# A change to a kernel

A Trainium2 kernel in raw Bass. Each change is traced through the code before it is run; then its result is given, and at the end why.

## The inputs

From the reference program:

~~~python
kernel_name = 'mk_xattn_ffn_d1_seqx_r4_17b2b6'
~~~

The reference program's inputs, by name, type and shape:

~~~text
x: float32 [1, 2048, 256]
ctx_1024: float32 [1, 1601, 256]
L0_xattn_w1: float32 [256, 1024]
L0_xattn_b1: float32 [1024]
L0_xattn_w2: float32 [1024, 256]
L0_xattn_b2: float32 [256]
L0_xattn_g1: float32 [256]
L0_xattn_beta1: float32 [256]
L0_xattn_g2: float32 [256]
L0_xattn_beta2: float32 [256]
L0_xattn_g3: float32 [256]
L0_xattn_beta3: float32 [256]
L0_ffn_wg: float32 [8, 256]
L0_ffn_w1: float32 [8, 512, 256]
L0_ffn_w3: float32 [8, 512, 256]
L0_ffn_w2: float32 [8, 256, 512]
~~~

## The kernel

This version passes the check below. Parts that the changes do not touch are left out, as marked.

~~~python
import numpy as np
import concourse.bass as bass
from concourse import mybir
from contextlib import ExitStack
F32, F16, U32, I32 = mybir.dt.float32, mybir.dt.float16, mybir.dt.uint32, mybir.dt.int32
ALU = mybir.AluOpType
ACT = mybir.ActivationFunctionType
X = mybir.AxisListType.X
P = 128
S, D = 2048, 256
L = 1601
DFF = 1024
# ... lines 13 to 42 left out
def xattn_ffn_moe(nc, x, z, zT, w1, w2, wgT, we, b1, rows, out):
    with ExitStack() as ctx:
# ... lines 45 to 174 left out
        before = inside(qst, 7 * NJ, [P, NJ], U32)
# ... lines 176 to 195 left out
        def hot_tiles(p):
            n = PHASES[p][2] - PHASES[p][1]
            return ph[:, 6144:6144 + pairs_of(p) * n].rearrange("p (k n) -> p k n", n=n)
        def spread(p):
            n = PHASES[p][2] - PHASES[p][1]
            home = ph[:, 6848:7424] if p < 2 else xin[:].rearrange("p q m d -> p (q m d)").bitcast(F16)
            return home[:, :pairs_of(p) * 3 * n].rearrange("p (k a n) -> p k a n", a=3, n=n)
        ps = [ctx.enter_context(nc.psum_tensor(f"ps{n}", [P, CH], F32)) for n in range(8)]
        C_CH = -(-L // CH)
        CW = [CH] * (C_CH - 1) + [L - CH * (C_CH - 1)]
        psT = ps[4:6]
        psO = ps[6:8]
        psQ = ps[2:4]
        acc = ps[4:8]
        p16 = probT[:, 1].rearrange("p a t c -> p (a t c)").rearrange("p (s a c) -> p s a c", s=4, a=2)
        names = """vec_in b1_in x_pair x_in0 x_in1 x_in2 x_in3 consts fill_made z_in0 z_in1 z_in2 z_in3 stage_in0 stage_in1 st_hi st_lo
            l0_stat l0_agg l0_var l0_rstd l0_nrm l0_vhi l0_vlo l0_tr l0_hi l0_lo
            s_scores s_exp s_lo s_pv s_rinv s_u s_stat s_agg s_var s_rstd s_nrm s_gam s_y
            c_scores c_cmax c_nmax c_bias c_exp c_lo c_t00 c_t01 c_t02 c_t10 c_t11 c_t12 c_pv c_rsum c_rinv c_u c_stat c_agg c_var
            c_rstd c_nrm c_gam c_y c_qtr c_qhi c_qlo c_q0 c_q1
            f_ytr f_yhi f_ylo f_up f_hi f_lo f_dn f_down f_xb
            n_yb n_u n_stat n_agg n_var n_rstd n_nrm n_gam n_cen n_x1 x2_in0 x2_in1
            m_stat m_agg m_var m_rstd m_h m_hhi m_hlo h_tr h_cp h_half r_logit r_lg r_rk r_used r_dl r_exp r_val r_cho r_rank r_run
            h_out x1_out fill_out r_count r_tab r_next r_made r_listed r_list chain links_p
            e_x0 e_x1 e_x2 e_x3 e_a0 e_a1 e_a2 e_a3 e_xtr e_xcp e_up e_sil e_act e_ahi e_alo e_down e_y
            e_add0 e_add1 e_add2 e_add3 e_ltr e_lcp""".split()
        sm = {n: sem(n) for n in names}
        SLOTS = 4
        def slot_of(q, n, r=P):
            return stage[:r, q, :n] if q < 2 else prob[:r, 1, (q - 2) * PW:(q - 2) * PW + n]
        def wide(n, a=None):
            return (lambda q: slot_of(q, n)) if a is None else \
                   (lambda q: slot_of(q, n).rearrange("p (a n) -> p a n", a=a))
        pieces = []
        for t in range(0, NZ - 1, 2):
            pieces.append((z[t * P:(t + 2) * P, :].rearrange("(a p) d -> p a d", p=P), wide(2 * D, 2),
                           zs[:, 0, t:t + 2, :], zs[:, 1, t:t + 2, :], 1.0))
        pieces.append((z[(NZ - 1) * P:L, :], lambda q: slot_of(q, D, ZR), zs[:ZR, 0, NZ - 1, :],
                       zs[:ZR, 1, NZ - 1, :], 1.0))
        for k in range(KD):
            for a, b in ((0, L // 2), (L // 2, L)):
                pieces.append((zT[k * P:(k + 1) * P, a:b], wide(b - a), zTs[:, 0, k, a:b], zTs[:, 1, k, a:b], 1.0))
        N_Z = len(pieces)
        for k in range(KD):
            for a in range(0, DFF, CH):
                pieces.append((w1[k * P:(k + 1) * P, a:a + CH], wide(CH), w1s[:, 0, k, a:a + CH],
                               w1s[:, 1, k, a:a + CH], WS))
        for k in range(0, KF, 2):
            pieces.append((w2[k * P:(k + 2) * P, :].rearrange("(a p) d -> p a d", p=P), wide(2 * D, 2),
                           w2s[:, 0, k:k + 2, :], w2s[:, 1, k:k + 2, :], WS))
        pieces.append((wgT.rearrange("(k p) e -> p k e", p=P), wide(KD * NE, KD), wgs[:, 0], wgs[:, 1], WS))
        def expert_piece(n):
            return (we[n, :, :] if isinstance(n, int) else we[bass.ds(n, 1), :, :].rearrange("a p c -> p (a c)"),
                    wide(CH), ew[:, n, 0, :], ew[:, n, 1, :], WS)
        N_SELF = 2 * NT - 4
        first = 2 * NP
        for n in range(first, first + N_SELF - len(pieces)):
            pieces.append(expert_piece(n))
        second = n + 1
        assert first >= FREE0
        assert second - 1 + NT - 1 < FREE1
        rest = list(range(second + NT - 1, NE * NP))
        def wait(eng, name, n):
            eng.wait_ge(sm[name], n)
        def self_load(sp, g):
            if g >= SLOTS:
                wait(sp, "st_lo", g - SLOTS + 1)
            sp.dma_start(pieces[g][1](g % SLOTS), pieces[g][0]).then_inc(sm[f"z_in{g % SLOTS}"], 16)
        def self_hi(act_, g):
            wait(act_, f"z_in{g % SLOTS}", 16 * (g // SLOTS + 1))
            nc.scalar.activation(pieces[g][2], pieces[g][1](g % SLOTS), ACT.Copy, scale=pieces[g][4]
                                 ).then_inc(sm["st_hi"], 1)
        def split_load(sp, piece, g, q):
            sp.wait_ge(sm["st_lo"], g - 1)
            sp.dma_start(piece[1](q), piece[0]).then_inc(sm[f"stage_in{q}"], 16)
        def split_hi(act_, piece, g, q):
            act_.wait_ge(sm[f"stage_in{q}"], 8 * (g - (N_SELF + q)) + 16)
            nc.scalar.activation(piece[2], piece[1](q), ACT.Copy, scale=piece[4]).then_inc(sm["st_hi"], 1)
        def split_lo(dve, piece, g, q):
            dve.wait_ge(sm["st_hi"], g + 1)
# ... lines 276 to 283 stand in the diff
        def step_from(i):
            return sum(STEP_PIECES[:i]) + sum(len(CHUNK_PIECES[u]) for t, u in FIRST.items() if t < i)
        def chunk_from(u):
            return sum(STEP_PIECES[:4 * u + 6]) + sum(len(CHUNK_PIECES[b]) for b in range(u))
        def split_step(fn, eng, i):
            for m in range(step_from(i), step_from(i) + STEP_PIECES[i]):
                split_cross(fn, eng, m)
        def split_chunk(fn, eng, u, f):
            if f in CHUNK_PIECES[u]:
                split_cross(fn, eng, chunk_from(u) + CHUNK_PIECES[u].index(f))
        G_FF = N_SELF + len(cross)
        in_zT = -(-(z0 + 2 * NZ * D) // (2 * CH))
        rest = [n for n in rest if n >= in_zT] + [n for n in rest if n < in_zT]
        R_ZT = NE * NP - in_zT
        REST_AT = {3: {0: 1, 1: 2, 2: 3, 3: 4, 5: 5, 6: 6, 7: 7}, 4: {1: 8, 3: 9, 5: 10, 6: 11, 7: 12}}
        assert len(rest) == 13
        PLACES = 10
        def rest_place(m):
            n = m % PLACES
            if n < 4:
                return prob[:, 0, n * CH:(n + 1) * CH], f"z_in{n}", 16 * (N_SELF // SLOTS + m // PLACES + 1)
            if n < 6:
                q = (G_FF + n) % 2
                return stage[:, q, :CH], f"stage_in{q}", 16 * ((G_FF - N_SELF + 1 - q) // 2 + 1)
            return prob[:, 1, (n - 6) * CH:(n - 5) * CH], f"x_in{n - 6}", 32
        def rest_load(sp, m):
            n = m % PLACES
            if m >= PLACES:
                wait(sp, "st_lo", G_FF + m - PLACES + 1)
            elif 4 <= n < 6:
                wait(sp, "st_lo", G_FF + n - 5)
            else:
                wait(sp, "f_up", 3 * KF)
                for p in range(len(TURNS)):
                    sp.wait_ge(sm[f"c_t{n // 6}{p}"], 16 * (NT // 2))
            place, name, _ = rest_place(m)
            sp.dma_start(place, expert_piece(rest[m])[0]).then_inc(sm[name], 16)
        def rest_hi(act_, m):
            piece = expert_piece(rest[m])
            place, name, count = rest_place(m)
            wait(act_, name, count)
            nc.scalar.activation(piece[2], place, ACT.Copy, scale=piece[4]).then_inc(sm["st_hi"], 1)
        def rest_lo(dve, m):
            piece = expert_piece(rest[m])
            wait(dve, "st_hi", G_FF + m + 1)
            nc.vector.scalar_tensor_tensor(piece[3], rest_place(m)[0], piece[4], piece[2], ALU.mult,
                                           ALU.subtract).then_inc(sm["st_lo"], 1)
        def bridge_dve():
            nc.vector.memset(bridge[:, 0:1], 0.0)
        def bridge_pool(col):
            nc.gpsimd.tensor_tensor(bridge[:, col:col + 1], expo[:, 0:1], expo[:, 0:1], ALU.mult)
        UNITS = ((0, 0, TB), (1, 0, TB), (2, 0, TB), (3, 0, 2), (3, 2, 2))
        AFTER = {5: 0, 9: 1, 13: 2, NT - 1: 3}
        AFTER_OF = {u: i for i, u in AFTER.items()}
        FIRST = {5: 0, 9: 1, 13: 2}
        FIRST_OUT = (8, 12)
        X_AT = ((), (0,), (1,), (2,), (3,), (4,), (5,), (6,), (7,), (8,), (9,), (10,), (11, 12, 13), (14, 15), ())
        def cols(u):
            return slice(0, UNITS[u][2] * P)
        GROUPS = []
        for j in range(NB):
            for k in range(TB * j + 1):
                GROUPS.append((j, [(k, 0, 0)]))
            GROUPS.append((j, [(TB * j + 1, 1, 0), (TB * j + 3, 3, 3 * P)]))
            GROUPS.append((j, [(TB * j + 2, 2, 0)]))
        NG = len(GROUPS)
        LAG = 2
        LAST_OF = [max(n for n, (j, _) in enumerate(GROUPS) if j == b) for b in range(NB)]
        def width_of(parts):
            return sum((TB - t0) * P for _, t0, _ in parts)
        L0_TRANS = {1: 1, 5: 2, 12: 3}
        L0_STATS = {2: 2, 9: 3}
        L0_NORM = {3: 2, 10: 3}
        L0_LOS = {1: 1, 5: 2, 12: 3}
        L0_VLO = {2: 1, 6: 2, 13: 3}
        S_ROWS = {LAST_OF[j] + LAG: j for j in range(NB - 1)}
        S_NORM = {LAST_OF[j] + LAG + 2: j for j in range(NB - 1)}
        FILL_AT = 8
        Q_AT = LAST_OF[2] + 3
        C_EARLY_AT = NG - 3
# ... lines 364 to 410 left out
        def _(sp):
# ... lines 412 to 456 left out
            for i in range(NT - 1):
# ... lines 458 to 460 left out
                loads(step_from(i), step_from(i) + STEP_PIECES[i])
# ... lines 462 to 469 left out
                if i in FIRST:
# ... lines 471 to 473 left out
                    loads(chunk_from(u), chunk_from(u) + len(CHUNK_PIECES[u]))
# ... lines 475 to 734 left out
        def _(act_):
# ... lines 736 to 819 left out
            def ffn(u):
                j = UNITS[u][0]
                for f in range(KF):
# ... lines 823 to 825 left out
                    if u < 3:
                        split_chunk(split_hi, act_, u, f)
# ... lines 828 to 1297 left out
        def _(dve):
# ... lines 1299 to 1440 left out
            for s in range(NG):
# ... lines 1442 to 1454 left out
                for n in pieces_at(s):
                    split_lo(dve, pieces[n], n, n % SLOTS)
# ... lines 1457 to 1488 left out
            def c_step(i):
                q = i % 2
                split_step(split_lo, dve, i)
# ... lines 1492 to 1521 left out
            def y_lo(un):
                for k in range(KD):
                    wait(dve, "f_yhi", KD * un + k + 1)
                    v.tensor_tensor(ybT(un, 1, k)[:, cols(un)], psY(un, k), ybT(un, 0, k)[:, cols(un)],
                                    ALU.subtract).then_inc(sm["f_ylo"], 1)
            def hid_lo(un, f):
                n, w = un * KF + f, UNITS[un][2] * P
# ... lines 1529 to 1653 left out
                                       ALU.add).then_inc(sm["r_list"], 1)
            def table_counts(p):
                wait(dve, "r_count", p + 1)
                if p < 2:
                    dve.wait_ge(sm["c_y"], 14 + 2 * p)
                cut = cuts if p == 2 else cutf
                v.tensor_tensor(used, count_cols(p).unsqueeze(2).broadcast_to([P, NE, NT]),
                                cut[:].unsqueeze(1).broadcast_to([P, NE, NT]), ALU.is_gt).then_inc(sm["r_used"], 1)
            def table_starts(p):
                _, n0, n1 = PHASES[p]
                nj, n = n1 - n0, NE - 1
                pa = past[:, :nj, :]
                wait(dve, "r_used", p + 1)
                link(v.tensor_reduce(ntile[:], used, X, ALU.add))
                if p:
                    link(v.tensor_tensor(rem[:], ntile[:], taken[:], ALU.subtract))
                else:
                    link(v.tensor_copy(rem[:], ntile[:]))
                link(v.tensor_tensor(upto, rem[:].unsqueeze(1).broadcast_to([P, NE, NE]), tri8[:], ALU.mult))
                link(v.tensor_reduce(icum[:], upto, X, ALU.add))
                link(v.tensor_tensor(pa, icum[:, :n].unsqueeze(1).broadcast_to([P, nj, n]),
                                     jot[:, :nj].unsqueeze(2).broadcast_to([P, nj, n]), ALU.is_le))
            def table_keys(p):
                _, n0, n1 = PHASES[p]
                nj, n = n1 - n0, NE - 1
                pa, ju, at = past[:, :nj, :], jump[:, :nj, :], slice(n0, n1)
                if p:
                    link(v.scalar_tensor_tensor(skip[:, :n], rem[:, :n], -1.0, more[:, :n], ALU.mult, ALU.add))
                else:
                    link(v.tensor_scalar(skip[:], rem[:], -1.0, float(BL), ALU.mult, ALU.add))
                link(v.tensor_tensor(ju, pa, skip[:, :n].unsqueeze(1).broadcast_to([P, nj, n]), ALU.mult))
                link(v.tensor_reduce(tabf[:, 1, at], ju, X, ALU.add))
                if p:
                    link(v.scalar_tensor_tensor(tkey[:, at], tabf[:, 1, at], taken[:, 0:1], jot[:, :nj], ALU.add, ALU.add))
                else:
                    link(v.tensor_tensor(tkey[:, at], tabf[:, 1, at], jot[:, :nj], ALU.add))
            def table_experts(p):
                _, n0, n1 = PHASES[p]
                at = slice(n0, n1)
                link(v.tensor_reduce(tabf[:, 0, at], past[:, :n1 - n0, :], X, ALU.add))
                v.tensor_scalar(tab[:, 0, at], tabf[:, 0, at], float(NP), None, ALU.mult).then_inc(sm["r_tab"], 1)
            def table_rest(p):
                _, n0, n1 = PHASES[p]
                nj, n = n1 - n0, NE - 1
                link(v.tensor_tensor(differ[:, n0 + 1:n1], tabf[:, 0, n0 + 1:n1], tabf[:, 0, n0:n1 - 1], ALU.not_equal))
                v.scalar_tensor_tensor(before[:, n0 + 1:n1], differ[:, n0 + 1:n1], 16.0, adds[:, n0:n1 - 1],
                                       ALU.mult, ALU.add).then_inc(sm["r_next"], 1)
                if p < 2:
                    link(v.tensor_tensor(more[:], rem[:], icum[:], ALU.subtract))
                    link(v.tensor_scalar(more[:], more[:], float(nj), 0.0, ALU.add, ALU.max))
                    if p:
                        link(v.tensor_tensor(more[:], more[:], rem[:], ALU.min))
                        link(v.tensor_tensor(taken[:], taken[:], more[:], ALU.add))
                    else:
                        link(v.tensor_tensor(taken[:], more[:], rem[:], ALU.min))
                    link(v.scalar_tensor_tensor(more[:, :n], taken[:, 1:], float(BL), taken[:, :n], ALU.add,
                                                ALU.subtract))
            def moments(j):
                for m in range(TB):
                    out_stats(j, m)
                out_moments(j)
            for i in range(NT - 1):
                q = i % 2
                if i not in AFTER:
                    c_step(i)
                    continue
                un = AFTER[i]
                split_step(split_lo, dve, i)
                c_los(i + 1, 0)
                y_lo(un)
                for c in range(1, C_CH):
                    c_los(i + 1, c)
                residual("c_", i, q)
                sums("c_", 1 - q, C_CH, i + 1, C_CH * (i + 2))
                if i + 4 < NT:
                    q_lo(i + 4)
                hid_lo(un, 0)
                if un:
                    h_lo(un - 1)
                row_stats("c_", i, q)
                hid_lo(un, 1)
                row_aggr("c_", i, q)
                row_var("c_", i, q)
                hid_lo(un, 2)
                for f in range(3, KF):
                    hid_lo(un, f)
                    split_chunk(split_lo, dve, un, f)
                    if un and f == 5:
                        choose_read(un - 1)
                        choose(un - 1)
                    if un and f == 7:
                        place_read(un - 1)
                        if un == 2:
                            table_counts(0)
                            table_starts(0)
                if un:
                    place(un - 1)
                c_max(i + 2, q, 2)
                c_max(i + 2, q, 0)
                for m in range(TB):
                    out_tile(un, m)
                c_max(i + 2, q, 1)
                c_max(i + 2, q, 3)
                c_bias(i + 2, q)
            i, q = NT - 1, (NT - 1) % 2
            for f in range(5):
                hid_lo(3, f)
                if f == 0:
                    out_stats(2, 0)
                    out_stats(2, 1)
                    rest_lo(dve, 0)
                if f == 1:
                    out_stats(2, 2)
                    out_stats(2, 3)
                    out_moments(2)
                if f in REST_AT[3]:
                    rest_lo(dve, REST_AT[3][f])
            table_keys(0)
            table_experts(0)
            for f in ROWS:
                f("c_", i, q)
            hid_lo(3, 5)
            hid_lo(3, 6)
            hid_lo(3, 7)
            rows_hot(0)
            y_lo(4)
            for f in range(5, KF):
                if f in REST_AT[3]:
                    rest_lo(dve, REST_AT[3][f])
            for f in range(KF):
                hid_lo(4, f)
                if f == 0:
                    rows_hot(1)
                if f == 1:
                    tiles_hot(0)
                    spread_vals(0)
                if f == 2:
                    list_read(0)
                    for m in range(TB):
                        x1_stats(2, m)
                    x1_aggr(2)
                if f == 3:
                    for m in range(2):
                        out_tile(NB - 1, m)
                if f == 4:
                    h_norm(2)
                if f == 5:
                    h_lo(2)
                if f in REST_AT[4]:
                    rest_lo(dve, REST_AT[4][f])
            table_rest(0)
            for m in range(2, TB):
                out_tile(NB - 1, m)
            choose_read(2)
            choose(2)
            def gated(n, q):
                dve.wait_ge(sm["e_sil"], n + 1)
                v.scalar_tensor_tensor(ps[2 * q + 1][:], ps[2 * q + 1][:], 1.0 / WS, sil[:, q, :], ALU.mult,
                                       ALU.mult).then_inc(sm["e_act"], 1)
            def act_lo(n, s):
                dve.wait_ge(sm["e_ahi"], n + 1)
                v.tensor_tensor(arow[:, s, 1, :], ps[2 * (s % 2) + 1][:], arow[:, s, 0, :],
                                ALU.subtract).then_inc(sm["e_alo"], 1)
            def weighted(n, s):
                dve.wait_ge(sm["e_down"], n + 1)
                if n == ACT_END - BEHIND:
                    wait(dve, "e_y", n)
# ... lines 1821 to 1931 left out
~~~

## The check

Each version is built for the chip and then run in the instruction-level simulator with its race detector on. The run must end, and the outputs must be finite and agree with the reference within bounds. A version can fail by a data race, a semaphore race, a deadlock, NaN or inf, wrong values, a read of memory that it has not written, or a refusal by the build. The simulator fills memory that was never written with NaN and refuses most reads of bytes that still belong to an earlier tile.

## Change 1, to the kernel above

~~~diff
--- before.py
+++ after.py
@@ -276,8 +276,8 @@
             nc.vector.scalar_tensor_tensor(piece[3], piece[1](q), piece[4], piece[2], ALU.mult,
                                            ALU.subtract).then_inc(sm["st_lo"], 1)
         cross = list(range(first)) + list(range(second, second + NT - 1))
-        STEP_PIECES = (0, 1, 2, 2, 2, 1, 0, 2, 0, 2, 0, 2, 0, 1, 0, 0)
-        CHUNK_PIECES = {0: (3, 4, 5, 6), 1: (3, 5, 6, 7), 2: (3, 5, 6, 7)}
+        STEP_PIECES = (0, 0, 1, 1, 1, 0, 1, 1, 1, 1, 0, 1, 1, 0, 0, 0)
+        CHUNK_PIECES = {0: (1, 2, 3, 4, 5, 6, 7), 1: (2, 3, 4, 5, 6, 7), 2: (2, 3, 4, 6, 7)}
         assert sum(STEP_PIECES) + sum(map(len, CHUNK_PIECES.values())) == len(cross)
         def split_cross(fn, eng, n):
             fn(eng, expert_piece(cross[n]), N_SELF + n, n % 2)
~~~

### Trace

1. The single hunk replaces two tables. STEP_PIECES changes how many expert pieces are split in each cross step. CHUNK_PIECES changes which hidden chunks f of units 0, 1 and 2 carry one. Touched through them are the `stage` slots 0 and 1, the `ew` pieces, and the semaphores `stage_in0`, `stage_in1`, `st_hi` and `st_lo`. No shape, PSUM bank or operand changes.

2. Does the build's assert hold? The old steps sum to 15 and the old chunks to 4+4+4 = 12, giving 27. The new steps sum to 9 (i = 2, 3, 4, 6, 7, 8, 9, 11, 12) and the new chunks to 7+6+5 = 18, giving 27. `len(cross)` is unchanged, so `assert sum(STEP_PIECES) + sum(map(len, CHUNK_PIECES.values())) == len(cross)` passes.

3. Do the piece numbers stay contiguous? `chunk_from(0) = sum(STEP_PIECES[:6])` = 0+0+1+1+1+0 = 3, so chunk 0 owns m = 3..9. `step_from(6)` = 3+7 = 10. `chunk_from(1) = sum(STEP_PIECES[:10])` + 7 = 7+7 = 14, and `step_from(10)` = 7+7+6 = 20. `chunk_from(2)` = sum of the first 14 (9) + 13 = 22, ending at 27. Numbering has no gap or overlap.

4. Early trips. NT = 2048/128 = 16 and N_SELF = 2·16−4 = 28. Pieces m = 0, 1, 2 fall to steps 2, 3, 4, so g = 28, 29, 30. On the vector side `c_step` calls `split_step(split_lo, dve, i)` for each. Provided all 28 self pieces are counted, `st_lo` stands at 31 when step 5 begins. At i = 5, `split_step` handles no piece, since STEP_PIECES[5] = 0.

5. Does each queue visit every f in the new table? SP goes by piece count, not by f, here with `loads(chunk_from(u), chunk_from(u) + len(CHUNK_PIECES[u]))`. ACT runs `for f in range(KF)` with `split_chunk(split_hi, act_, u, f)` when u < 3, so f = 1 and f = 2 are visited. DVE at i = 5 prints `hid_lo(un, 0)`, then `hid_lo(un, 1)`, then `hid_lo(un, 2)`, none with a `split_chunk` beside it. Only `for f in range(3, KF):` has `split_chunk(split_lo, dve, un, f)`. The old tables started at f = 3 and matched that range; the new unit 0 starts at 1, units 1 and 2 at 2. The DVE therefore never splits m = 3 and m = 4 of chunk 0.

6. Does the shortfall only lose low halves, or does it stop the queues? Follow the counts, with g = 28 + m:
 - Load m = 3 (g = 31) waits `sm["st_lo"], g - 1` = 30, met by 31.
 - Load m = 4 (g = 32) waits for 31, met.
 - Load m = 5 (g = 33) waits for 32. The DVE has supplied 31.
 - ACT at f = 1 and f = 2 raises `st_hi` to 33. At f = 3, index(3) = 2 gives m = 5, slot 1, and `split_hi` waits for `stage_in1` ≥ 8·(33−29)+16 = 48, the third load on that slot. Only m = 1 and m = 3 have been loaded there, giving 32.
 - DVE at f = 3 also selects m = 5, and `split_lo` waits for `st_hi` ≥ 34, while it holds 33.

7. Can another increment break this ring? `st_lo` is raised by `split_lo` and `rest_lo`. The printed `rest_lo` calls come after the loop over i on the same DVE stream, beyond the blocked wait. The other `st_hi` source, `rest_hi`, needs a rest load; a place outside the reused stage slots waits for `f_up` 3·KF = 24, and the stage places wait for `st_lo` near G_FF = 55. Neither is within reach during unit 0. The order of ACT's own f_hi work around `split_chunk` is left out, but either order leaves the three waits closed: SP on `st_lo` 32, ACT on `stage_in1` 48, DVE on `st_hi` 34 or earlier on a hidden chunk.

8. Is a slot overwritten before this? Load m = 4 enters slot 0 after `st_lo` ≥ 31, which covers the low split of m = 2. Load m = 3 enters slot 1 after 30, which covers m = 1. Both are ordered by `split_load`'s wait. The overwrite of unsplit m = 3 by load m = 5 never occurs, because that load is never issued.

9. Remaining places. Unit 1 (f = 2, m = 14) and unit 2 (f = 2, m = 22) omit a DVE split in the same manner, but execution does not reach them.

10. Weighing: the build's assert passes and no printed access races ahead of the stall. The missed f = 1 and f = 2 low splits starve `st_lo` on every schedule, so the forecast is a deadlock in unit 0's chunk loop at f = 3. It outranks missing `ew` low halves, which would matter only if the run went on.

Verdict before the run: it deadlocks (chance of passing: 2 in 100).

### Result

The version deadlocked.

~~~text
DeadlockException: Deadlock detected!
simulate(): machine quiescent with 64 timeline(s) still parked — deadlock:
  core 0 I-12454: parked on SemWait { wait: SyncWait { sync_type: semaphore, id: 115, ant_name: Some("st_hi"), wait_mode: sem_ge_imm, wait_value: Some(34), wait_reg: None }, receive_overhead_ns: 7 }
  core 0 I-216: parked on SemWait { wait: SyncWait { sync_type: semaphore, id: 116, ant_name: Some("st_lo"), wait_mode: sem_ge_imm, wait_value: Some(32), wait_reg: None }, receive_overhead_ns: 0 }
  core 0 I-2190: parked on SemWait { wait: SyncWait { sync_type: semaphore, id: 114, ant_name: Some("stage_in1"), wait_mode: sem_ge_imm, wait_value: Some(48), wait_reg: None }, receive_overhead_ns: 8 }
[cut]
~~~

## Trying a fix

Steps 5 and 6 found this fault. Of the printed waits, `st_lo` 32 is SP's load m = 5, `stage_in1` 48 ACT's split at f = 3, and `st_hi` 34 DVE's low split there. DVE must supply the low splits of f = 1 and 2 in every unit. The message is cut.

~~~diff
--- before.py
+++ after.py
@@ -1736,4 +1736,6 @@
                 row_var("c_", i, q)
                 hid_lo(un, 2)
+                for f in (1, 2):
+                    split_chunk(split_lo, dve, un, f)
                 for f in range(3, KF):
                     hid_lo(un, f)
~~~

The failing run had reached exactly this point, with `st_hi` 33 in place, so the two new splits can run and raise `st_lo` to 33, which frees SP's load m = 5 and then ACT and DVE. `split_chunk` skips f = 1 in units 1 and 2. All 27 cross pieces are then split in order. Remaining risk: left-out waits in units 1 and 2, and m = 24, now split at f = 4 instead of f = 5. Chance of passing: 88 in 100.

The patched version passed the check.

The patched version passed, but it was not run on a chip. The failing run had not stopped exactly at the place of the new calls: DVE had passed it and `hid_lo(un, 3)`, and was parked at the low split of f = 3. The run confirms that the two added calls cure the stall; the same two lines cover f = 2 of units 1 and 2. The cause's "low splits of f = 1 and 2 in every unit" is too wide: in `CHUNK_PIECES` f = 1 carries a piece in unit 0 alone, and unit 3 has none. One placement is given up: m = 3 gets its low split after `hid_lo(un, 2)`, not beside f = 1.

## Why change 1 failed

The rule is the code's own count: SP may reuse a `stage` slot after `st_lo` has counted its low split, so each piece needs one load on SP, one high split on ACT and one low split on DVE, in number order. The old tables named no f below 3, which kept the DVE's hand-written f = 0, 1 and 2 harmless. A chip would hang too (not run): the Trainium skill's page on debugging hangs names unsatisfiable semaphore waits as a cause.

The trace in hindsight. The trace's forecast was right. Step 5 decided it by comparing the f values that ACT and DVE visit, and step 6 gave the three thresholds, all of which the message prints. Two details of step 7 are incomplete. It calls `rest_hi` the other `st_hi` source, but `self_hi` raises `st_hi` too; its 28 increments are already in step 6's count. It gives `f_up` as the wait for rest places outside the stage slots, but rest loads m = 10 to 12 wait for `st_lo` 56 to 58 there, which is also out of reach. The conclusion stands. Step 7 left open where DVE stops, and the message settles it: DVE stopped on `st_hi`, not on a hidden chunk. The omissions that step 9 names were not reached in the failing run; the patched version closes them with the same loop over f = 1 and f = 2.

To carry over. When a table that assigns pieces to loop positions is edited, check that each queue using it (here load, high split and low split) handles every piece listed, in number order, hand-peeled iterations included. An assert on the total count does not show this.
